# A change to a kernel

A Trainium2 kernel in raw Bass. Each change is traced through the code before it is run; then its result is given, and at the end why.

## The inputs

From the reference program:

~~~python
kernel_name = 'mk_flamingo_gated_d1_seqx_r4_e0b8fb'
~~~

The reference program's inputs, by name, type and shape:

~~~text
x: float32 [8, 512, 512]
ctx_2048: float32 [8, 1601, 512]
mask_BxS2_bk0: bool [8, 1601]
g_xattn: float32 [1]
g_ffn: float32 [1]
L0_ffn_w_gate: float32 [2048, 512]
L0_ffn_w_up: float32 [2048, 512]
L0_ffn_w_down: float32 [512, 2048]
~~~

## The kernel

This version passes the check below. Parts that the changes do not touch are left out, as marked.

~~~python
from contextlib import ExitStack
import concourse.bass as bass
from concourse import mybir
F32 = mybir.dt.float32
F32R = mybir.dt.float32r
BF16 = mybir.dt.bfloat16
I32 = mybir.dt.int32
U8 = mybir.dt.uint8
ALU = mybir.AluOpType
ACT = mybir.ActivationFunctionType
AX = mybir.AxisListType
NB = 8
NT = 4
T = NB * NT
D = 512
DC = D // 128
M = 1601
NS = 13
HEAD = M - 12 * 128
I = 2048
EPS = 1e-5
SCALE = float(D) ** -0.5
NEG = 1e30
MAGIC = 12582912.0
# ... lines 25 to 31 left out
class Queues:
# ... lines 33 to 36 left out
    def op(self, eng, fn, waits=(), inc=None, by=1):
        def run(e):
            for s, v in waits:
                if v > 0:
                    e.wait_ge(s.h, v)
            ins = fn(e)
            if inc is not None:
                ins.then_inc(inc.h, by)
        self.q[eng].append(run)
        if inc is not None:
            inc.n += by
    def plain(self, eng, fn):
        self.q[eng].append(fn)
    def begin(self, eng, j):
        def run(e):
            cm = e.If(self.live[eng] > j)
            cm.__enter__()
            self.open[eng].append(cm)
# ... lines 55 to 66 left out
def flamingo(nc, x, ctxt, mask, gx, gf, wg_d, wu_d, wd_d, ident_d, lower_d, slots_d, rows_d, out):
# ... lines 68 to 70 left out
    with ExitStack() as ctx:
        def sb(name, shape, dt):
            return ctx.enter_context(nc.sbuf_tensor(name, shape, dt))
        def sem(name):
            return Sem(ctx.enter_context(nc.semaphore(name)))
# ... lines 76 to 78 left out
        S = sb("S", [128, NS, 512], F32)
# ... lines 80 to 94 left out
        ident = sb("ident", [128, 128], F32)
        ones = sb("ones", [128, 128], F32)
        onesr = sb("onesr", [128, 2], F32R)
        mk = sb("mk", [104, 128], U8)
        fl = sb("fl", [104, 1], F32)
        slotc = sb("slotc", [128, NS], F32)
        mT = sb("mT", [128, NB, NS], F32)
        pf = sb("pf", [128, 2, NB, NS], F32)
        bias = sb("bias", [128, NB * NS], F32)
        rI = sb("rI", [1, NB * NS], I32)
        nI = sb("nI", [1, NB], I32)
# ... lines 106 to 112 stand in the diff
        nw = sb("nw", [128, 3, NT], F32)
        rst = sb("rst", [128, 3, NT], F32)
        nb = sb("nb", [128, 3, NT], F32)
        fo = sb("fo", [128, 2, NT], F32)
        wacc = sb("wacc", [128, 12], F32)
# ... lines 118 to 125 stand in the diff
        sg_ = sb("sg_", [128, T, 2], F32)
        hp = sb("hp", [128, T, 4], F32)
        hm = sb("hm", [128, T], F32)
        hs = sb("hs", [128, T], F32)
        hi = sb("hi", [128, T], F32)
        hf = sb("hf", [128, T], F32)
        magic = sb("magic", [128, 2], F32)
        tick = sb("tick", [128, 1], F32)
        P = ctx.enter_context(nc.psum_tensor("P", [128, 8, 512], F32))
        with ExitStack() as part:
            stw = part.enter_context(nc.sbuf_tensor("stw", [128, 2, 2048], F32))
            junk = part.enter_context(nc.sbuf_tensor("junk", [128, 2048], BF16))
        with ExitStack() as part:
            wd = part.enter_context(nc.sbuf_tensor("wd", [128, 16, D], BF16))
            hqT = part.enter_context(nc.sbuf_tensor("hqT", [128, 2, 16, 128], BF16))
        xTh, xTl = xT[:, 0], xT[:, 1]
# ... lines 142 to 148 stand in the diff
        mkf = Sf[0:104, 4736:4864]
        lower = Sf[0:104, 4864:5072]
# ... lines 151 to 156 stand in the diff
        c_in, c_mk0, c_mk, c_g = sem("c_in"), sem("c_mk0"), sem("c_mk"), sem("c_g")
        c_one = sem("c_one")
        c_v, c_pe = sem("c_v"), sem("c_pe")
# ... lines 160 to 166 stand in the diff
        s_kt, s_h, s_l = sem("s_kt"), sem("s_h"), sem("s_l")
        s_k1 = [sem(f"s_k1_{j}") for j in range(NS)]
        s_k2 = [sem(f"s_k2_{j}") for j in range(NS)]
        s_qk, s_ss, s_tt, s_mx = (sem(n) for n in ("s_qk", "s_ss", "s_tt", "s_mx"))
        s_bx, s_dg, s_bm = sem("s_bx"), sem("s_dg"), sem("s_bm")
        s_kc, s_kn, s_sub, s_ex, s_pc, s_p, s_pv = (
            sem(n) for n in ("s_kc", "s_kn", "s_sub", "s_ex", "s_pc", "s_p", "s_pv"))
        s_fi, s_fin, s_tk = sem("s_fi"), sem("s_fin"), sem("s_tk")
        b_v, b_xn, b_xi, b_xr, b_xq = (sem(n) for n in ("b_v", "b_xn", "b_xi", "b_xr", "b_xq"))
        b_xt = [sem(f"b_xt{i}") for i in range(2)]
        b_g, b_u, b_sg, b_hh, b_hp, b_hm, b_hr, b_hq = (
            sem(n) for n in ("b_g", "b_u", "b_sg", "b_hh", "b_hp", "b_hm", "b_hr", "b_hq"))
        b_ht = [sem(f"b_ht{i}") for i in range(2)]
        b_d, b_y = sem("b_d"), sem("b_y")
        s_out = [sem(f"s_out{b}") for b in range(NB)]
# ... lines 182 to 185 left out
        def load_x(b):
            waits = [(s_wq, 10)] if b == 2 else [(s_wq, 11)] if b == 3 else [(s_out[b - 4], 16 * NT)] if b >= 4 else []
            s = NT * b % RING
            op("sp", lambda e: e.dma_start(xr[:, s:s + NT, :], x_t[b]), waits=waits, inc=s_x[b], by=16)
        op("sp", lambda e: e.dma_start(ident[:, :], ident_d), inc=c_in, by=16)
        load_x(0)
        op("sp", lambda e: e.dma_start(lower[:, :], lower_d), inc=c_in, by=16)
        op("sp", lambda e: e.dma_start(slotc[:, :], slots_d), inc=c_in, by=16)
        op("sp", lambda e: e.dma_start(rowc[:, :], rows_d), inc=c_in, by=16)
        places = [stw[:, 0], stw[:, 1], h[:, 0], xr[:, 8:12, :].rearrange("p t d -> p (t d)"),
                  xr[:, 12:16, :].rearrange("p t d -> p (t d)"), h[:, 1]]
        def stage(k):
            return places[k % NW]
        def load_chunk(k):
            m, c = divmod(k, 4)
            dst = stage(k)
# ... lines 202 to 204 left out
            else:
                w = wd_d[128 * c:128 * c + 128, :]
            op("sp", lambda e: e.dma_start(dst, w), waits=[(s_wq, k - NW + 1)], inc=s_wl[k % NW], by=16)
        for k in range(NW):
            load_chunk(k)
# ... lines 210 to 261 stand in the diff
                e.wait_ge(c_tab.h, 1)
                Q.live[eng] = e.value_load(nI[0:1, b:b + 1], min_val=0, max_val=NS)
            Q.plain(eng, run)
        def fill(eng, sems, count):
            def run(e):
                e.drain().then_inc(sems[0].h, count)
                for s in sems[1:]:
                    e.sem_inc(s.h, count)
            Q.plain(eng, run)
# ... lines 271 to 273 left out
        def stats_end(r, used):
# ... lines 275 to 291 left out
            pn(lambda e: e.tensor_tensor(a, rst[:, r, :], mv[:, r, :, 0], ALU.mult))
            pn(lambda e: e.tensor_scalar(nb[:, r, :], a, -1.0, None, ALU.mult), inc=s_rs)
# ... lines 294 to 299 left out
        def stats2(b, t):
            stats_tile(NT * b + t, [(s_fin, NT * b + t + 1)])
            if t == NT - 1:
                ln2[b] = stats_end(1 + b % 2, [(b_xn, NT * (b - 1))])
        def weight_abs(k):
            op("act", lambda e: e.activation(junk[:, :], stage(k), ACT.Abs, accum_out=wacc[:, k:k + 1]),
               waits=[(s_wl[k % NW], 16 * (k // NW + 1)), (s_ab, s_ab.n)], inc=s_ab)
        def weight_scale(m):
            op("dve", lambda e: e.tensor_reduce(wsum[:, m:m + 1], wacc[:, 4 * m:4 * m + 4], AX.X, ALU.add),
               waits=[(s_ab, 4 * m + 4)], inc=s_ws)
            op("pool", lambda e: e.partition_all_reduce(wtot[:, m:m + 1], wsum[:, m:m + 1], 128,
                                                        bass.bass_isa.ReduceOp.add),
               waits=[(s_ws, m + 1)], inc=s_wa)
# ... lines 313 to 338 stand in the diff
                dst = wd[:, :, 128 * c:128 * c + 128]
            op("sp", lambda e: e.dma_start_transpose(dst, w), waits=[(s_wq, k + 1)], inc=turned(k)[0], by=16)
            if k + NW < 12:
                load_chunk(k + NW)
        def turn_blocks(src, bank, waits):
            def tr(e):
                for c in range(DC):
                    ins = e.transpose(P[:, bank, 128 * c:128 * c + 128], src[:, 128 * c:128 * c + 128], ident[:, :])
                return ins
            op("pe", tr, waits=waits + [(c_in, 64)], inc=s_kt)
        def split(bank, dst_h, dst_l, waits):
            ps = P[:, bank, :].rearrange("p (c n) -> p c n", c=DC)
            op("act", lambda e: e.activation(dst_h, ps, ACT.Copy), waits=[(s_kt, s_h.n + 1)] + waits, inc=s_h)
            op("dve", lambda e: e.tensor_tensor(dst_l, ps, dst_h.bitcast(F32), ALU.subtract),
               waits=[(s_h, s_h.n)], inc=s_l)
        def query_norm(b, t):
# ... lines 355 to 363 stand in the diff
            def run(e):
                for s in sems[j:high]:
                    if b:
                        e.wait_ge(s.h, 16 * b)
                    e.sem_inc(s.h, 16)
            Q.plain("sp", run)
        def load_rows(b, j, waits, s):
            def run(e):
                e.wait_ge(c_tab.h, 1)
                for w, v in waits:
                    if v > 0:
                        e.wait_ge(w.h, v)
                row = e.value_load(rI[0:1, NS * b + j:NS * b + j + 1], min_val=0, max_val=NB * M - 128)
                e.dma_start(kr[:, j % KR, :], ctx_rows[bass.ds(row, 128), :]).then_inc(s.h, 16)
            Q.plain("sp", run)
        def loads(b, low, high, waits, sems):
            load_live("sp", b)
            def one(j):
                load_rows(b, j, waits(j), sems[j])
            def tail(eng, j):
                if j < high:
                    fill_loads(sems, b, j, high)
# ... lines 386 to 398 left out
        def scores(b):
            n0 = NS * b
# ... lines 401 to 403 left out
            def turn(j):
                if j == 0:
                    at["k"] = s_kt.n
                waits = [(s_k1[j], 16 * (b + 1)), (s_l, at["k"] + max(j - 1, 0)), (b_y, NT * (b - 2))]
# ... lines 408 to 410 left out
            def parts(j):
                split(KTB[j % 2], kTh[:, j % 2], kTl[:, j % 2], [(s_qk, n0 + j - 1) if j >= 2 else (s_pv, n0)])
            def qk(j):
                base = at["k"]
                def run(e):
                    k = 0
                    for c in range(DC):
                        for kk, xx in ((kTh, xTh), (kTh, xTl), (kTl, xTh)):
                            ins = e.matmul(P[:, ST[j % 2], :], kk[:, j % 2, c, :], xx[:, c, :],
                                           start=(k == 0), stop=(k == 3 * DC - 1))
                            k += 1
                    return ins
                op("pe", run, waits=[(s_l, base + j + 1), (s_ss, n0 + max(j - 1, 0)), (s_fi, s_fi.n)], inc=s_qk)
            def store(j):
# ... lines 425 to 453 stand in the diff
                    fill(eng, sems, NS - j)
            def body(j):
                turn(j)
# ... lines 457 to 465 stand in the diff
                for e_ in engines:
# ... lines 467 to 485 stand in the diff
            def room(j):
                return [(s_kn, n0 + j - KR + 1) if j >= KR else (s_kt, seen)]
            def keys(j):
                op("act", lambda e: e.activation(kh[:, j % 2, :], kr[:, j % KR, :], ACT.Copy),
                   waits=[(s_k2[j], 16 * (b + 1)), (s_pv, n0 + j - 1) if j >= 2 else (s_qk, n0 + NS)], inc=s_kc)
                op("pool", lambda e: e.tensor_tensor(kl[:, j % 2, :], kr[:, j % KR, :], kh[:, j % 2, :].bitcast(F32),
                                                     ALU.subtract),
                   waits=[(s_kc, n0 + j + 1)], inc=s_kn)
            def sub(j):
                op("dve", lambda e: e.tensor_tensor(S[:, j, :], S[:, j, :], P[:, TB, :], ALU.subtract),
                   waits=[(s_bm, b + 1), (s_ss, n0 + j + 1)], inc=s_sub)
            def exp(j):
                op("act", lambda e: e.activation(S[:, j, :], S[:, j, :], ACT.Exp),
                   waits=[(s_sub, n0 + j + 1)], inc=s_ex)
            def parts(j):
                op("dve", lambda e: e.tensor_copy(ph[:, j % 2, :], S[:, j, :]),
                   waits=[(s_ex, n0 + j + 1), (s_pv, n0 + max(j - 1, 0))], inc=s_pc)
                op("dve", lambda e: e.tensor_tensor(pl[:, j % 2, :], S[:, j, :], ph[:, j % 2, :].bitcast(F32),
                                                    ALU.subtract),
                   waits=[(s_pc, n0 + j + 1)], inc=s_p)
            def pv(j):
                n = b_hh.n
                free = [(b_hh, n - 1), (b_hh, n - 1), (b_sg, n), (b_hh, n)] if n and j == 0 else [None] * NT
                for t in range(NT):
                    def run(e, t=t):
                        a, z = ph[:, j % 2, 128 * t:128 * t + 128], pl[:, j % 2, 128 * t:128 * t + 128]
                        for k, (w, v) in enumerate(((a, kh), (a, kl), (z, kh))):
                            ins = e.matmul(P[:, O[t], :], w, v[:, j % 2, :], start=(j == 0 and k == 0), stop=(k == 2),
                                           skip_group_check=True)
                            if k != 1:
                                ins = e.matmul(P[:, SUM, 2 * t:2 * t + 2], w, onesr[:, :],
                                               start=(j == 0 and k == 0 and t == 0), stop=(k == 2),
                                               skip_group_check=True)
# ... lines 519 to 525 stand in the diff
                if eng == "pe":
                    pv(j - 1)
                if j < NS:
                    fill(eng, sems[eng], NS - j)
            def body(j):
# ... lines 531 to 535 left out
            def others():
# ... lines 537 to 541 left out
                for s in (s_sub, s_pc, s_p, s_ex, s_kc, s_kn, s_pv):
                    s.n = n0 + NS
            return (lambda: loads(b, 0, KR, room, s_k2), lambda: keys(0), lambda: sub(0), lambda: exp(0),
                    lambda: parts(0), others)
        def silu_table(b):
            op("act", lambda e: e.activation(tick[:, :], ones[:, 0:1], ACT.Silu), waits=[(s_tk, b)], inc=s_tk)
        def readout(b):
            op("dve", lambda e: e.reciprocal(fo[:, 0, :], P[:, SUM, 0:2 * NT].rearrange("p (t a) -> p t a", a=2)[:, :, 0]),
               waits=[(s_pv, NS * (b + 1)), (s_fin, NT * b)], inc=s_fi)
            op("dve", lambda e: e.tensor_scalar(fo[:, 1, :], fo[:, 0, :], vld[:, b:b + 1], None, ALU.mult),
               waits=[(s_fi, s_fi.n)], inc=s_fi)
            for t in range(NT):
                op("dve", lambda e, t=t: e.scalar_tensor_tensor(
                    tile(NT * b + t), P[:, O[t], :], fo[:, 1, t:t + 1], tile(NT * b + t), ALU.mult, ALU.add),
                   waits=[(s_fi, s_fi.n)] if t == 0 else [], inc=s_fin)
        def pre_norm(i):
            b, t = divmod(i, NT)
            r = 1 + b % 2
            op("act", lambda e: e.activation(xn[:, i % 2, :], tile(i), ACT.Identity, bias=nb[:, r, t:t + 1],
                                             scale=rst[:, r, t:t + 1]),
               waits=[(s_rs, ln2[b]), (b_xq, i - 1)], inc=b_xn)
        def pre_max(i):
            op("dve", lambda e: e.tensor_reduce(am[:, i:i + 1], xn[:, i % 2, :], AX.X, ALU.max,
                                                apply_absolute_value=True),
               waits=[(b_xn, i + 1)], inc=b_v)
# ... lines 567 to 578 stand in the diff
            op("sp", lambda e: e.dma_start_transpose(xqT[:, i % 2], xq[:, :]),
               waits=[(b_xq, i + 1), (b_u, 4 * (i - 1))], inc=b_xt[i % 2], by=16)
        def gate_up(i, q, fin=0, turned=0):
            n = 4 * i + q
            for w, bank, s, m in ((wg, n % 2, b_g, 0), (wu, 2 + n % 2, b_u, 1)):
                def run(e, w=w, bank=bank):
                    for c in range(DC):
                        ins = e.matmul(P[:, bank, :], xqT[:, i % 2, c, :], w[:, 4 * q:4 * q + 4, c, :],
                                       start=(c == 0), stop=(c == DC - 1))
                    return ins
                waits = [(b_xt[i % 2], 16 * (i // 2 + 1)), (s_fin, fin and fin + 2 * q + m + 1), (s_l, turned)] + all_turned(m)
                waits.append((b_sg, n - 1) if m == 0 else (b_hh, n - 1))
                op("pe", run, waits=waits, inc=s)
        def silu(i, q):
            n = 4 * i + q
            op("act", lambda e: e.activation(sg[:, n % 2, :], P[:, n % 2, :], ACT.Silu, scale=sg_[:, i, 0:1]),
               waits=[(b_g, n + 1), (b_hh, n - 1), (b_xi, 2 * i + 2)], inc=b_sg)
        def hidden(i, q):
            n = 4 * i + q
            op("dve", lambda e: e.scalar_tensor_tensor(h[:, i % 2, 512 * q:512 * q + 512], P[:, 2 + n % 2, :],
                                                       sg_[:, i, 1:2], sg[:, n % 2, :], ALU.mult, ALU.mult),
               waits=[(b_u, n + 1), (b_sg, n + 1), (b_hq, 2 * (i - 1)), (s_wq, 12 if i else 9)], inc=b_hh)
        def hid_max(i, q):
            op("dve", lambda e: e.tensor_reduce(hp[:, i, q:q + 1], h[:, i % 2, 512 * q:512 * q + 512], AX.X, ALU.max,
                                                apply_absolute_value=True),
               waits=[(b_hh, 4 * i + q + 1)], inc=b_hp)
        def hid_scale(i):
            op("dve", lambda e: e.tensor_reduce(hm[:, i:i + 1], hp[:, i, :], AX.X, ALU.max),
               waits=[(b_hp, 4 * i + 4)], inc=b_hm)
# ... lines 608 to 618 stand in the diff
               waits=[(b_hr, 2 * i + a + 1)] + ([(b_ht[(i - 1) % 2], 16 * ((i - 1) // 2 + 1))] if i else []), inc=b_hq)
            if a == 1:
                op("sp", lambda e: e.dma_start_transpose(hqT[:, i % 2], hq[:, :]),
                   waits=[(b_hq, 2 * i + 2), (b_d, i - 1), (s_ab, 12)], inc=b_ht[i % 2], by=16)
        def bank(i):
            return KTB[0] if i % NT == NT - 1 and i // NT + 2 < NB else DB
        def down(i):
            def run(e):
                for c in range(16):
                    ins = e.matmul(P[:, bank(i), :], hqT[:, i % 2, c, :], wd[:, c, :], start=(c == 0), stop=(c == 15))
                return ins
            op("pe", run, waits=[(b_ht[i % 2], 16 * (i // 2 + 1)), (b_y, i), (s_l, s_l.n) if bank(i) == KTB[0] else (s_sub, s_sub.n)] + all_turned(2), inc=b_d)
        def finish(i):
            op("dve", lambda e: e.scalar_tensor_tensor(tile(i), P[:, bank(i), :], hf[:, i:i + 1], tile(i), ALU.mult, ALU.add),
               waits=[(b_d, i + 1)], inc=b_y)
# ... lines 634 to 678 stand in the diff
        pre_cast(0)
        pre_norm(1)
# ... lines 681 to 686 stand in the diff
            live = i < T
            att = live and b < NB
            more = live and c < NB
            if att and t == 0:
                k_load, k_turn, k_parts, k_others = scores(b)
                k_load()
            if att and t == 1:
                v_load, v_keys, v_sub, v_exp, v_parts, v_others = values(b)
                v_load()
            for q in range(4):
                if live:
# ... lines 698 to 718 stand in the diff
                        hid_round(i - 1, 1)
                    elif q <= 2:
# ... lines 721 to 741 stand in the diff
                        stats2(b, 2 * q)
                        stats2(b, 2 * q + 1)
                    if more and (t, q) in ((2, 1), (3, 0), (3, 2)):
                        query_norm(c, 1 + ((2, 1), (3, 0), (3, 2)).index((t, q)))
                    if more and (t, q) in ((3, 0), (3, 2)):
# ... lines 747 to 777 stand in the diff
                load_x(g + 3)
        def end(e):
            for s in s_out:
                e.wait_ge(s.h, 16 * NT)
        Q.plain("sp", end)
        block = ctx.enter_context(nc.Block())
        def play(name):
            def run(e):
                for f in Q.q[name]:
                    f(e)
            return run
# ... lines 789 to 793 left out
def kernel(x, ctx_2048, mask_BxS2_bk0, g_xattn, g_ffn, L0_ffn_w_gate, L0_ffn_w_up, L0_ffn_w_down):
# ... lines 795 to 799 left out
    lower = np.zeros((104, 2, NB, NS), np.float32)
# ... lines 801 to 818 left out
~~~

## The check

Each version is built for the chip and then run in the instruction-level simulator with its race detector on. The run must end, and the outputs must be finite and agree with the reference within bounds. A version can fail by a data race, a semaphore race, a deadlock, NaN or inf, wrong values, a read of memory that it has not written, or a refusal by the build. The simulator fills memory that was never written with NaN and refuses most reads of bytes that still belong to an earlier tile.

## Change 1, to the kernel above

~~~diff
--- before.py
+++ after.py
@@ -106,7 +106,7 @@
         vld = sb("vld", [128, NB], F32)
         g2 = sb("g2", [1, 2], F32)
         tg = sb("tg", [128, 2], F32)
-        mx = sb("mx", [128, NB, NT, NS], F32)
+        mrun = sb("mrun", [128, 512], F32)
         bmx = sb("bmx", [128, NT], F32)
         bst = sb("bst", [128, NT, 6], F32)
         mv = sb("mv", [128, 3, NT, 2], F32)
@@ -118,8 +118,7 @@
         wsum = sb("wsum", [128, 3], F32)
         wtot = sb("wtot", [128, 3], F32)
         ws = sb("ws", [128, 3], F32)
-        thr = sb("thr", [128, 3, 2], F32)
-        cw = sb("cw", [128, 3], F32)
+        winv = sb("winv", [128, 3], F32)
         am = sb("am", [128, T], F32)
         xs = sb("xs", [128, T], F32)
         xi = sb("xi", [128, T], F32)
@@ -142,7 +141,7 @@
         kTh = kh[:, :, :].rearrange("p r (c n) -> p r c n", c=DC)
         kTl = kl[:, :, :].rearrange("p r (c n) -> p r c n", c=DC)
         Sf = S[:, :, :].rearrange("p a b -> p (a b)")
-        E = Sf[:, 0:NB * NS * NS].rearrange("p (b j c) -> p b j c", b=NB, j=NS)
+        E = Sf[0:1, 0:NB * NS * NS].rearrange("p (b j c) -> p b j c", b=NB, j=NS)
         EM = Sf[:, 1536:1536 + NB * NS * NS].rearrange("p (b j c) -> p b j c", b=NB, j=NS)
         ER = Sf[0:1, 3072:3072 + NB * NS * NS].rearrange("p (b j c) -> p b j c", b=NB, j=NS)
         fb = Sf[0:104, 4608:4736]
@@ -151,6 +150,7 @@
         rowc = Sf[0:1, 5072:5176]
         rS = Sf[0:1, 5176:5280]
         mS = Sf[:, 5280:5384]
+        pm = Sf[:, 5384:5488].rearrange("p (b c) -> p b c", b=NB)
         O = [0, 2, 1, 3]
         ST, TB, SUM, DB = [5, 7], 6, 7, 6
         QT, KTB = [5, 7], [4, 3]
@@ -160,7 +160,8 @@
         c_tab, c_tg = sem("c_tab"), sem("c_tg")
         s_x = [sem(f"s_x{b}") for b in range(NB)]
         s_wl = [sem(f"s_wl{c}") for c in range(NW)]
-        s_ab, s_ws, s_wa, s_wq, s_vw = (sem(n) for n in ("s_ab", "s_ws", "s_wa", "s_wq", "s_vw"))
+        s_ab, s_ws, s_wa, s_wr, s_wm, s_wq, s_vw = (
+            sem(n) for n in ("s_ab", "s_ws", "s_wa", "s_wr", "s_wm", "s_wq", "s_vw"))
         s_wt = [[sem(f"s_wt{m}{r}") for r in range(2)] for m in range(3)]
         s_st_, s_pn, s_rs = sem("s_st_"), sem("s_pn"), sem("s_rs")
         s_xn = sem("s_xn")
@@ -210,52 +211,45 @@
         load_x(1)
         op("pool", lambda e: e.memset(mk[:, :], 0), inc=c_mk0)
         op("pool", lambda e: e.memset(ones[:, :], 1.0), inc=c_one)
-        op("pool", lambda e: e.memset(mx[:, :, :, :], -3e38), inc=c_one)
         op("pool", lambda e: e.memset(magic[:, 0:1], MAGIC), inc=c_one)
         op("pool", lambda e: e.memset(magic[:, 1:2], -MAGIC), inc=c_one)
-        for b in range(NB):
-            op("act", lambda e, b=b: e.dma_start(
-                mk[12 * b:12 * b + 12, :], mask[b, HEAD:M].rearrange("(c m) -> c m", m=128)),
-               waits=[(c_mk0, 1)] if b == 0 else [], inc=c_mk, by=16)
+        op("act", lambda e: e.dma_start(mk[0:96, :],
+                                        mask[:, HEAD:M].rearrange("b (c m) -> b c m", m=128)),
+           waits=[(c_mk0, 1)], inc=c_mk, by=16)
         op("act", lambda e: e.dma_start(mk[96:104, 0:HEAD], mask[:, 0:HEAD]), inc=c_mk, by=16)
         op("act", lambda e: e.dma_start(g2[:, 0:1], gx.rearrange("(a n) -> a n", a=1)), inc=c_g, by=16)
         op("act", lambda e: e.dma_start(g2[:, 1:2], gf.rearrange("(a n) -> a n", a=1)), inc=c_g, by=16)
+        def slots(p):
+            return slotc[0:p, :].unsqueeze(1).unsqueeze(3).broadcast_to([p, NB, NS, NS])
         def tables():
             def dv(fn, waits=()):
                 op("dve", fn, waits=list(waits) + [(c_v, c_v.n)], inc=c_v)
-            dv(lambda e: e.tensor_copy(mkf[:, :], mk[:, :]), [(c_mk, 144)])
+            dv(lambda e: e.tensor_copy(mkf[:, :], mk[:, :]), [(c_mk, 32)])
             dv(lambda e: e.tensor_reduce(fl[:, :], mkf[:, :], AX.X, ALU.max))
             dv(lambda e: e.tensor_scalar(fb, ones[0:104, :], fl[:, 0:1], None, ALU.mult), [(c_one, 1)])
-            op("pe", lambda e: e.transpose(P[:, TB, 0:104], mkf[:, :], ident[0:104, 0:104]),
+            op("pe", lambda e: e.transpose(P[:, 2, 0:104], mkf[:, :], ident[0:104, 0:104]),
                waits=[(c_v, 3), (c_in, 64)], inc=c_pe)
-            op("pe", lambda e: e.matmul(P[:, 5, 0:208], fb, lower[:, :], start=True, stop=True), inc=c_pe)
-            op("pe", lambda e: e.matmul(P[:, 7, 0:2], ones[0:1, :], g2[:, :], start=True, stop=True),
+            op("pe", lambda e: e.matmul(P[:, 0, 0:208], fb, lower[:, :], start=True, stop=True), inc=c_pe)
+            op("pe", lambda e: e.matmul(P[:, 1, 0:2], ones[0:1, :], g2[:, :], start=True, stop=True),
                waits=[(c_g, 32)], inc=c_pe)
-            op("act", lambda e: e.activation(tg[:, :], P[:, 7, 0:2], ACT.Tanh), waits=[(c_pe, 3)], inc=c_tg)
+            op("act", lambda e: e.activation(tg[:, :], P[:, 1, 0:2], ACT.Tanh), waits=[(c_pe, 3)], inc=c_tg)
             op("act", lambda e: e.activation(onesr[:, :], ones[:, 0:2], ACT.Copy), waits=[(c_one, 1)], inc=c_tg)
-            dv(lambda e: e.tensor_copy(mT[:, :, 0:12], P[:, TB, 0:96].rearrange("p (b c) -> p b c", b=NB)), [(c_pe, 1)])
-            dv(lambda e: e.tensor_copy(mT[:, :, 12], P[:, TB, 96:104]))
-            dv(lambda e: e.tensor_copy(pf[:, :, :, :], P[:, 5, 0:208].rearrange("p (a b c) -> p a b c", a=2, b=NB)),
+            dv(lambda e: e.tensor_copy(mT[:, :, 0:12], P[:, 2, 0:96].rearrange("p (b c) -> p b c", b=NB)), [(c_pe, 1)])
+            dv(lambda e: e.tensor_copy(mT[:, :, 12], P[:, 2, 96:104]))
+            dv(lambda e: e.tensor_copy(pf[:, :, :, :], P[:, 0, 0:208].rearrange("p (a b c) -> p a b c", a=2, b=NB)),
                [(c_pe, 2)])
             dv(lambda e: e.tensor_scalar(vld[:, :], pf[:, 0, :, 12], 1.0, tg[:, 0:1], ALU.min, ALU.mult), [(c_tg, 1)])
             dv(lambda e: e.tensor_copy(nI[:, :], pf[0:1, 0, :, 12]))
             dv(lambda e: e.tensor_tensor(pf[:, 0], pf[:, 0], pf[:, 1], ALU.mult))
-            for b in range(NB):
-                op("dve", lambda e, b=b: e.tensor_tensor(
-                    E[:, b], pf[:, 0, b, :].unsqueeze(1).broadcast_to([128, NS, NS]),
-                    slotc[:, :].unsqueeze(2).broadcast_to([128, NS, NS]), ALU.is_equal),
-                   waits=[(c_v, c_v.n)] if b == 0 else [], inc=c_v)
-            for b in range(NB):
-                op("dve", lambda e, b=b: e.tensor_tensor(
-                    EM[:, b], E[:, b], mT[:, b, :].unsqueeze(1).broadcast_to([128, NS, NS]), ALU.mult),
-                   waits=[(c_v, c_v.n)] if b == 0 else [], inc=c_v)
-            for b in range(NB):
-                op("dve", lambda e, b=b: e.tensor_tensor(
-                    ER[:, b], E[0:1, b],
-                    rowc[:, NS * b:NS * b + NS].unsqueeze(1).broadcast_to([1, NS, NS]), ALU.mult), inc=c_v)
+            dv(lambda e: e.tensor_tensor(pm, pf[:, 0], mT[:, :, :], ALU.mult))
+            dv(lambda e: e.tensor_tensor(EM, pm.unsqueeze(2).broadcast_to([128, NB, NS, NS]), slots(128), ALU.is_equal))
             dv(lambda e: e.tensor_reduce(mS[:, :], EM.rearrange("p b j c -> p (b j) c"), AX.X, ALU.add))
+            dv(lambda e: e.tensor_scalar(bias[:, :], mS[:, :], 1.0, NEG, ALU.subtract, ALU.mult))
+            dv(lambda e: e.tensor_tensor(E, pf[0:1, 0].unsqueeze(2).broadcast_to([1, NB, NS, NS]), slots(1),
+                                         ALU.is_equal))
+            dv(lambda e: e.tensor_tensor(ER, E, rowc.rearrange("p (b c) -> p b c", b=NB).unsqueeze(2)
+                                         .broadcast_to([1, NB, NS, NS]), ALU.mult))
             dv(lambda e: e.tensor_reduce(rS[:, :], ER.rearrange("p b j c -> p (b j) c"), AX.X, ALU.add))
-            dv(lambda e: e.tensor_scalar(bias[:, :], mS[:, :], 1.0, NEG, ALU.subtract, ALU.mult))
             op("dve", lambda e: e.tensor_copy(rI[:, :], rS[:, :]), waits=[(c_v, c_v.n)], inc=c_tab)
         def load_live(eng, b):
             def run(e):
@@ -313,26 +307,25 @@
         def weight_thresholds(m):
             op("dve", lambda e: e.tensor_scalar(ws[:, m:m + 1], wtot[:, m:m + 1], 2.0 ** -20, EPS, ALU.mult, ALU.add),
                waits=[(s_wa, m + 1)], inc=s_vw)
-            op("dve", lambda e: e.tensor_scalar(thr[:, m, 0:1], ws[:, m:m + 1], 0.5, None, ALU.mult),
-               waits=[(s_vw, s_vw.n)], inc=s_vw)
-            op("dve", lambda e: e.tensor_scalar(thr[:, m, 1:2], ws[:, m:m + 1], -0.5, None, ALU.mult), inc=s_vw)
-            if m < 2:
-                op("dve", lambda e: e.tensor_scalar(cw[:, m:m + 1], ws[:, m:m + 1], -1.0, None, ALU.mult), inc=s_vw)
-            else:
-                op("dve", lambda e: e.tensor_scalar(cw[:, m:m + 1], ws[:, m:m + 1], tg[:, 1:2], -1.0, ALU.mult, ALU.mult),
-                   waits=[(c_tg, 1)], inc=s_vw)
+            op("dve", lambda e: e.reciprocal(winv[:, m:m + 1], ws[:, m:m + 1]), waits=[(s_vw, s_vw.n)], inc=s_vw)
+            if m == 2:
+                op("dve", lambda e: e.tensor_scalar(ws[:, 2:3], ws[:, 2:3], tg[:, 1:2], None, ALU.mult),
+                   waits=[(c_tg, 1), (s_vw, s_vw.n)], inc=s_vw)
         def turned(k):
             m, c = divmod(k, 4)
             return s_wt[m][c % 2], 16 * (c // 2 + 1)
         def all_turned(m):
             return [turned(4 * m + 2), turned(4 * m + 3)]
+        def weight_round(k):
+            op("act", lambda e: e.activation(stage(k), stage(k), ACT.Identity, bias=magic[:, 0:1],
+                                             scale=winv[:, k // 4:k // 4 + 1]),
+               waits=[(s_vw, s_vw.n), (c_one, 3), (s_ab, k + 1)], inc=s_wr)
         def weight_quant(k):
             m, c = divmod(k, 4)
             w = wqn[:, k % 2, :]
-            op("dve", lambda e: e.tensor_scalar(w, stage(k), thr[:, m, 0:1], None, ALU.is_gt),
-               waits=[(s_vw, s_vw.n)] + ([turned(k - 2)] if k >= 2 else []), inc=s_vw)
-            op("dve", lambda e: e.scalar_tensor_tensor(w, stage(k), thr[:, m, 1:2], w, ALU.is_lt, ALU.subtract),
-               waits=[(s_vw, s_vw.n)], inc=s_wq)
+            op("dve", lambda e: e.tensor_scalar(w, stage(k), MAGIC, -1.0, ALU.subtract, ALU.max),
+               waits=[(s_wr, k + 1)] + ([turned(k - 2)] if k >= 2 else []), inc=s_wm)
+            op("dve", lambda e: e.tensor_scalar(w, w, 1.0, None, ALU.min), waits=[(s_wm, k + 1)], inc=s_wq)
             if m < 2:
                 dst = (wg, wu)[m][:, 4 * c:4 * c + 4].rearrange("p t c i -> p (t c) i")
             else:
@@ -355,9 +348,9 @@
             op("act", lambda e: e.activation(xa[:, :], tile(NT * b + t), ACT.Identity, bias=nb[:, 0, t:t + 1],
                                              scale=rst[:, 0, t:t + 1]),
                waits=[(s_rs, ln1[b]), (s_kt, s_kt.n)], inc=s_xn)
-        def query_turn(b, t):
+        def query_turn(b, t, fi=0):
             turn_blocks(xa[:, :], QT[t % 2], [(s_xn, s_xn.n), (s_l, s_kt.n - 1 if t else s_kt.n), (s_ss, NS * b),
-                                              (s_fi, 2 * b if t % 2 else 0)])
+                                              (s_fi, fi)])
         def query_split(b, t):
             split(QT[t % 2], xTh[:, :, 128 * t:128 * t + 128], xTl[:, :, 128 * t:128 * t + 128], [(s_qk, NS * b)])
         def fill_loads(sems, b, j, high):
@@ -425,29 +418,21 @@
                 op("act", lambda e: e.activation(S[:, j, :], P[:, ST[j % 2], :], ACT.Identity,
                                                  bias=bias[:, n0 + j:n0 + j + 1], scale=SCALE),
                    waits=[(s_qk, n0 + j + 1), (s_p, n0), (c_tab, 1)], inc=s_ss)
-            def tr(j):
-                def run(e):
-                    for t in range(NT):
-                        ins = e.transpose(P[:, TB, 128 * t:128 * t + 128], S[:, j, 128 * t:128 * t + 128], ident[:, :])
-                    return ins
-                op("pe", run, waits=[(s_ss, n0 + j + 1), (s_mx, n0 + j), (s_sub, n0), (b_y, b_d.n)], inc=s_tt)
             def peak(j):
-                op("dve", lambda e: e.tensor_reduce(mx[:, b, :, j], P[:, TB, :].rearrange("p (t m) -> p t m", t=NT),
-                                                    AX.X, ALU.max),
-                   waits=[(s_tt, n0 + j + 1), (c_one, 2)], inc=s_mx)
+                if j == 0:
+                    op("dve", lambda e: e.tensor_copy(mrun[:, :], S[:, 0, :]),
+                       waits=[(s_ss, n0 + 1), (s_tt, b)], inc=s_mx)
+                else:
+                    op("dve", lambda e: e.tensor_tensor(mrun[:, :], mrun[:, :], S[:, j, :], ALU.max),
+                       waits=[(s_ss, n0 + j + 1), (s_mx, n0 + j)], inc=s_mx)
             def tail(eng, j):
                 if eng == "pe":
                     qk(j - 1)
-                    if j >= 2:
-                        tr(j - 2)
-                    tr(j - 1)
-                    sems = [s_kt, s_qk, s_tt]
+                    sems = [s_kt, s_qk]
                 elif eng == "act":
                     store(j - 1)
                     sems = [s_h, s_ss]
                 elif eng == "dve":
-                    if j >= 2:
-                        peak(j - 2)
                     peak(j - 1)
                     sems = [s_l, s_mx]
                 if j < NS:
@@ -457,9 +442,7 @@
                 parts(j)
                 qk(j - 1)
                 store(j - 1)
-                if j >= 2:
-                    tr(j - 2)
-                    peak(j - 2)
+                peak(j - 1)
             def others():
                 loads(b, KR, NS, room, s_k1)
                 engines = ("pe", "act", "dve")
@@ -467,19 +450,25 @@
                     load_live(e_, b)
                 nest(engines, body, tail)
                 s_kt.n = s_h.n = s_l.n = at["k"] + NS
-                for s in (s_qk, s_ss, s_tt, s_mx):
+                for s in (s_qk, s_ss, s_mx):
                     s.n = n0 + NS
             return lambda: loads(b, 0, KR, room, s_k1), lambda: turn(0), lambda: parts(0), others
         def peaks(b):
-            op("dve", lambda e: e.tensor_reduce(bmx[:, :], mx[:, b, :, :], AX.X, ALU.max),
-               waits=[(s_mx, NS * (b + 1)), (s_dg, b)], inc=s_bx)
+            def tr(e):
+                for t in range(NT):
+                    ins = e.transpose(P[:, TB, 128 * t:128 * t + 128], mrun[:, 128 * t:128 * t + 128], ident[:, :])
+                return ins
+            op("pe", tr, waits=[(s_mx, NS * (b + 1)), (s_sub, NS * b), (b_y, b_d.n)], inc=s_tt)
+        def peaks_find(b):
+            op("dve", lambda e: e.tensor_reduce(bmx[:, :], P[:, TB, :].rearrange("p (t m) -> p t m", t=NT),
+                                                AX.X, ALU.max), waits=[(s_tt, b + 1), (s_dg, b)], inc=s_bx)
             op("pool", lambda e: e.tensor_tensor(dg[:, :, :], ident[:, :].unsqueeze(1).broadcast_to([128, NT, 128]),
                                                  bmx[:, :].unsqueeze(2).broadcast_to([128, NT, 128]), ALU.mult),
                waits=[(s_bx, b + 1), (s_bm, b), (c_in, 64)], inc=s_dg)
         def peaks_spread(b):
             op("pe", lambda e: e.matmul(P[:, TB, :], ones[:, :], dg[:, :, :].rearrange("p t n -> p (t n)"),
                                         start=True, stop=True),
-               waits=[(s_dg, b + 1), (c_one, 1), (b_y, b_d.n)], inc=s_bm)
+               waits=[(s_dg, b + 1), (c_one, 1)], inc=s_bm)
         def values(b):
             n0 = NS * b
             seen = s_kt.n
@@ -519,7 +508,7 @@
                         return ins
                     waits = [free[t]] if free[t] else []
                     if t == 0:
-                        waits += [(s_p, n0 + j + 1), (s_kn, n0 + j + 1), (s_fin, NT * b), (s_ss, n0 + NS), (c_tg, 2)]
+                        waits += [(s_p, n0 + j + 1), (s_kn, n0 + j + 1), (s_fin, NT * b), (s_ss, n0 + NS), (c_tg, 2), (s_l, s_l.n)]
                     op("pe", run, waits=waits, inc=s_pv if t == NT - 1 else None)
             def tail(eng, j):
                 sems = {"dve": [s_sub, s_pc, s_p], "act": [s_kc, s_ex], "pool": [s_kn], "pe": [s_pv]}
@@ -567,12 +556,12 @@
             op("dve", lambda e: e.tensor_scalar(xs[:, i:i + 1], am[:, i:i + 1], 1.0 / 127.0, EPS, ALU.mult, ALU.add),
                waits=[(b_v, b_v.n)], inc=b_v)
             op("dve", lambda e: e.reciprocal(xi[:, i:i + 1], xs[:, i:i + 1]), waits=[(b_v, b_v.n)], inc=b_xi)
-            op("dve", lambda e: e.tensor_scalar(sg_[:, i, :], cw[:, 0:2], xs[:, i:i + 1], None, ALU.mult),
+            op("dve", lambda e: e.tensor_scalar(sg_[:, i, :], ws[:, 0:2], xs[:, i:i + 1], None, ALU.mult),
                waits=[(s_vw, s_vw.n)], inc=b_xi)
         def pre_round(i):
             op("act", lambda e: e.activation(xn[:, i % 2, :], xn[:, i % 2, :], ACT.Identity, bias=magic[:, 0:1],
                                              scale=xi[:, i:i + 1]),
-               waits=[(b_xi, 2 * i + 2), (c_one, 4)], inc=b_xr)
+               waits=[(b_xi, 2 * i + 2), (c_one, 3)], inc=b_xr)
         def pre_cast(i):
             op("dve", lambda e: e.tensor_scalar(xq[:, :], xn[:, i % 2, :], MAGIC, None, ALU.subtract),
                waits=[(b_xr, i + 1)] + ([(b_xt[(i - 1) % 2], 16 * ((i - 1) // 2 + 1))] if i else []), inc=b_xq)
@@ -608,11 +597,11 @@
             op("dve", lambda e: e.tensor_scalar(hs[:, i:i + 1], hm[:, i:i + 1], 1.0 / 127.0, EPS, ALU.mult, ALU.add),
                waits=[(b_hm, b_hm.n)], inc=b_hm)
             op("dve", lambda e: e.reciprocal(hi[:, i:i + 1], hs[:, i:i + 1]), waits=[(b_hm, b_hm.n)], inc=b_hm)
-            op("dve", lambda e: e.tensor_scalar(hf[:, i:i + 1], hs[:, i:i + 1], cw[:, 2:3], None, ALU.mult), inc=b_hm)
+            op("dve", lambda e: e.tensor_scalar(hf[:, i:i + 1], hs[:, i:i + 1], ws[:, 2:3], None, ALU.mult), inc=b_hm)
         def hid_round(i, a):
             v = h[:, i % 2, 1024 * a:1024 * a + 1024]
             op("act", lambda e: e.activation(v, v, ACT.Identity, bias=magic[:, 0:1], scale=hi[:, i:i + 1]),
-               waits=[(b_hm, 4 * i + 4), (c_one, 4)], inc=b_hr)
+               waits=[(b_hm, 4 * i + 4), (c_one, 3)], inc=b_hr)
         def hid_cast(i, a):
             op("act", lambda e: e.activation(hq[:, 1024 * a:1024 * a + 1024], h[:, i % 2, 1024 * a:1024 * a + 1024],
                                              ACT.Identity, bias=magic[:, 1:2]),
@@ -634,45 +623,57 @@
             op("sp", lambda e: e.dma_start(out_t[i], tile(i)), waits=[(b_y, i + 1)], inc=s_out[i // NT], by=16)
         for t in range(NT):
             stats1(0, t)
+        tables()
         for t in range(NT):
             query_norm(0, t)
             query_turn(0, t)
+            weight_abs(t)
             query_split(0, t)
-        tables()
-        for k in range(4):
-            weight_abs(k)
         weight_scale(0)
         k_load, k_turn, k_parts, k_others = scores(0)
         k_load()
         k_turn()
         k_parts()
+        weight_thresholds(0)
+        for k in (0, 1):
+            weight_round(k)
+            weight_quant(k)
         k_others()
-        weight_thresholds(0)
-        weight_quant(0)
-        weight_quant(1)
         weight_abs(4)
         weight_abs(5)
-        peaks(0)
-        peaks_spread(0)
-        for step in values(0):
-            step()
-        weight_quant(2)
-        weight_quant(3)
-        silu_table(0)
-        for k in (6, 7):
-            weight_abs(k)
-        weight_scale(1)
-        readout(0)
-        for t in range(NT):
-            stats2(0, t)
         for t in range(NT):
             stats1(1, t)
-        weight_thresholds(1)
+        peaks(0)
+        peaks_find(0)
+        for k in (2, 3):
+            weight_round(k)
+            weight_quant(k)
+        peaks_spread(0)
         for t in range(NT):
-            weight_quant(4 + t)
             query_norm(1, t)
             query_turn(1, t)
             query_split(1, t)
+        v_load, v_keys, v_sub, v_exp, v_parts, v_others = values(0)
+        v_load()
+        v_keys()
+        v_sub()
+        v_exp()
+        v_parts()
+        weight_abs(6)
+        weight_abs(7)
+        weight_scale(1)
+        v_others()
+        silu_table(0)
+        readout(0)
+        weight_thresholds(1)
+        for k in (4, 5):
+            weight_round(k)
+            weight_quant(k)
+        for t in range(NT):
+            stats2(0, t)
+        for k in (6, 7):
+            weight_round(k)
+            weight_quant(k)
         pre_norm(0)
         pre_max(0)
         pre_round(0)
@@ -681,6 +682,9 @@
         for k in range(8, 12):
             weight_abs(k)
         weight_scale(2)
+        weight_thresholds(2)
+        weight_round(8)
+        weight_quant(8)
         for i in range(T + 2):
             g, t = divmod(i, NT)
             b, c = g + 1, g + 2
@@ -698,21 +702,23 @@
                     gate_up(i, q, NT * b if att and t == 2 and q < 2 else 0, s_l.n if att and (t, q) == (1, 1) else 0)
                 if att and (t, q) == (0, 0):
                     k_turn()
+                if att and (t, q) == (1, 0):
+                    peaks(b)
                 if att and (t, q) == (1, 2):
                     peaks_spread(b)
                 if more and (t, q) in ((2, 3), (3, 1), (3, 3)):
-                    query_turn(c, 1 + ((2, 3), (3, 1), (3, 3)).index((t, q)))
+                    query_turn(c, 1 + ((2, 3), (3, 1), (3, 3)).index((t, q)), 2 * c)
                 if live:
                     silu(i, q)
-                if i == 0:
-                    if q == 0:
-                        weight_thresholds(2)
+                if i == 0 and q:
+                    weight_round(8 + q)
                     weight_quant(8 + q)
-                    if 1 <= q <= 2:
+                    if q <= 2:
                         load_x(1 + q)
                 if live:
                     hidden(i, q)
-                if i + 1 < T and q == 1:
+                fresh = att and t == 3
+                if i + 1 < T and q == 1 + fresh:
                     pre_round(i + 1)
                 if 1 <= i <= T:
                     if q == 0:
@@ -721,21 +727,25 @@
                         hid_cast(i - 1, q - 1)
                 if live and q:
                     hid_max(i, q - 1)
-                if i + 1 < T:
-                    if q == 0:
-                        pre_max(i + 1)
+                if fresh and q == 0:
+                    pre_norm(i + 1)
+                if i + 1 < T and q == fresh:
+                    pre_max(i + 1)
                 if i >= 3 and q == 1 and late:
                     finish(i - 3)
-                if i + 1 < T and q == 1:
+                if i + 1 < T and q == 1 + fresh:
                     pre_cast(i + 1)
+                if more and (t, q) == (2, 0):
+                    query_split(c, 0)
                 if att:
                     if (t, q) == (0, 1):
                         k_parts()
                     if more and t == (g == 0):
                         stats1(c, q)
                     if (t, q) == (1, 0):
-                        peaks(b)
                         v_keys()
+                    if (t, q) == (1, 1):
+                        peaks_find(b)
                     if (t, q) == (1, 3):
                         v_sub()
                     if t == 2 and q < 2:
@@ -747,31 +757,27 @@
                         query_split(c, 1 + q // 2)
             if i >= 2:
                 down(i - 2)
+            if att and t == 1:
+                if more:
+                    query_norm(c, 0)
+                v_exp()
+                v_parts()
+                v_others()
+                if more:
+                    query_turn(c, 0)
+                silu_table(b)
+                readout(b)
             if live:
-                if att and t == 1:
-                    v_exp()
-                    v_parts()
                 hid_max(i, 3)
                 hid_scale(i)
-                if i + 2 < T and not (att and t == 1):
+                hid_round(i, 0)
+                if i + 2 < T and not (att and t == 2):
                     pre_norm(i + 2)
-                hid_round(i, 0)
             late = not (att and t == 0) and i < T + 1
             if i >= 2 and not late:
                 finish(i - 2)
             if att and t == 0:
                 k_others()
-            if att and t == 1:
-                pre_norm(i + 2)
-                if more:
-                    query_norm(c, 0)
-                v_others()
-                if more:
-                    query_turn(c, 0)
-                readout(b)
-                silu_table(b)
-                if more:
-                    query_split(c, 0)
             if more and t == 3:
                 query_split(c, 3)
             if t == 2 and g >= 1 and g + 3 < NB:
~~~

### Trace

1. Hunks in order.
- Buffers: `mx` becomes `mrun` [128,512]; `thr` and `cw` go, `winv` comes. `E` keeps partition 0 only, and `pm` sits at Sf 5384:5488.
- Semaphores: `s_wr` and `s_wm` are added.
- Startup: the memset of `mx` goes and `c_one` ends at 3. Eight mask DMAs become one, so `c_mk` ends at 32.
- `tables`: PE results move from banks 6, 5, 7 to banks 2, 0, 1, and the equality products become batched 4-D operations.
- Weights: round on ACT, clamp on DVE, with a positive scale in `ws`.
- `query_turn` takes `fi`. Per-slot transposes go; `peak` keeps a running max; `peaks` splits into PE and `peaks_find`.
- `pv` gains `(s_l, s_l.n)`. The prologue and main loop are reordered.

2. Space: `mrun` adds 2048 bytes per partition and `mx` frees 8*4*13*4 = 1664. `thr`, `cw` and `winv` change by -24, -12, +12. Net growth is 360 bytes. Inside Sf (6656 elements), E ends at 1352, EM spans 1536..2888, ER 3072..4424, and `fb` starts at 4608. `pm` starts where `mS` ends, so nothing overlaps.

3. Mask DMA: the destination `mk[0:96, :]` is [96,128] and the source is [8,12,128]. Element counts agree at 12288, and the row order 12*b+c matches the old loop. The destination steps partitions in dim 0 only, as the Trainium skill's SBUF page demands. Ranks differ; whether the builder accepts that does not show in the printed lines. Two DMAs of 16 give 32, the awaited total. The memset is ordered by `(c_mk0, 1)`.

4. Table algebra: `pf[:, 0]` after its product is a slot number or 0. `pm` is that times the mask bit, so `pm == slot` equals the old `E*mT`, provided slots start at 1; the old E needed that too, since unflagged chunks carry 0. `slots(p)` is [p,NB,NS,NS] varying along j, and `pm.unsqueeze(2)` varies along b and c, the old orientation. Each operand has three free dimensions; the skill's scalar-operand page lists the instruction as three 3-D patterns, and its SBUF page gives a 4-D tensor layout. The DVE chain waits on `c_v.n` each time, and `bias` precedes `c_tab`.

5. Banks in `tables`: could banks 0, 1, 2 still be read when `pv` or `gate_up` writes them? The first `pv` waits `(c_tg, 2)`, covering the tanh read of bank 1, and `(s_p, ...)`, raised by DVE long after it read banks 2 and 0. `query_turn(0, t)` uses banks 5 and 7, no longer touched by tables. Closed.

6. Counts: `c_one` is 1 for ones, then 2 and 3 for the magic columns. All waits of 4 became 3, and the `(c_one, 2)` wait left with the old peak.

7. Weight path, k=0: `weight_round(0)` waits `s_vw` (winv ready) and `(s_ab, 1)`, so the abs read precedes the in-place write. DVE waits `(s_wr, 1)`, computes `max(v-MAGIC,-1)`, then after `(s_wm, 1)` takes min 1. The result is clamp(round(w/ws)), positive sign, matched by `sg_` and `hf` reading `ws`. For m=2, the tg multiply waits for the reciprocal's `s_vw`.
`hf` has no `s_vw` wait: is `ws[:, 2]` finished? `weight_quant(8)` on DVE waits `(s_wr, 9)`, and round 8 waited for the final `s_vw`. Closed.

8. Stage reuse: stages 6 and 7 are `stw`, overlapped by `wd`. Transpose 8 waits `(s_wq, 9)`, after `s_wm` 7 and 8, hence after both reads. `hqT` over `junk` waits `(s_ab, 12)`. Chunk 8 is in `h[:, 0]`; `hidden(0, q)` waits `s_wq` 9, and later tiles wait 12 for chunk 11 in `h[:, 1]`. At i=0, q=1 handles chunk 9 then `load_x(2)` (wait 10); q=2 handles 10 then `load_x(3)` (wait 11). The last, q=3, handles 11. SP order has no backward wait.

9. Running max, batch b. Slot 0 copies S after `(s_ss, n0+1)` and `(s_tt, b)`; `s_tt` now rises once per batch, so b means the previous transposes have read `mrun`. Slot 5 waits `s_ss` n0+6 and `s_mx` n0+5. The last live slot runs in `tail`, then `fill` drains and lifts `s_mx` to n0+13. Is `mrun` unwritten with few live slots? `body(j)` and `tail(j)` process j-1, and `turn(0)` and `parts(0)` are outside the nest, which suggests slot 0 always runs; the body of `nest` is left out. Dead slots contribute nothing, like the old -3e38.

10. Counter bookkeeping: `s_tt` left both the PE fill list and the reset loop, consistent with one increment per batch. S is altered by `sub` only after `s_bm`, itself after `s_mx`, so no peak read is overtaken.

11. Bank 6: `peaks(b)` waits `s_sub` 13b (previous reads) and `b_y` at `b_d.n` (all issued downs consumed). `peaks_find` reads, Pool builds `dg`, and `peaks_spread` waits `s_dg`. No `down` is issued between (1,0) and (1,2), so dropping `b_y` is harmless. The following down at t=1 is tile 4(g-1)+3, where g+1 = b < NB selects bank 4, leaving bank 6 alone.

12. Query turns before `values(0)`: banks 5 and 7 wait `(s_ss, 13)`. SUM is also bank 7; does `pv` overwrite an unsplit query? The new `(s_l, s_l.n)` makes the first tile of every `pv` wait for all splits. With `fi=0` in the prologue, no SUM data exists yet. In the loop `2 * c` equals the readout total of batch b. `query_turn(c, 0)` uses bank 5, which `pv` never touches.

13. Loop shifts: `pre_norm(i+2)` is skipped at t=2 and done as `pre_norm(i+1)` at (3,0). Its `ln2[b]` was set at (2,1). Then max at q=1, round and cast at q=2, before `gate_up(i+1, 0)`. At t=1, tile 4g+3 is normalized after `hid_round`, waiting on a cast already issued. Each tile is normalized once, in order, including the last group, where `fresh` is false.

14. Deadlock at t=1: `v_others` now precedes `hid_max(i, 3)`. `pv` waits only for `b_hh` and `b_sg`, already issued in the q loop; `readout` follows `pv`; `query_split(c, 0)` at (2,0) follows its turn and comes before turn 1 at (2,3). `stats1(1)` before `stats2(0)` matches the loop's existing interleaving. No cycle appears.

15. Weighing: no race or count error shows. The residual risks are the builder's treatment of the [96,128] against [8,12,128] DMA and of the three-free-dimension operands. The riskiest new access is `pv` into SUM bank 7 after the moved query turns, closed by `(s_l, s_l.n)`. The forecast is a pass.

Verdict before the run: it passes the check (chance of passing: 82 in 100).

### Result

The version passed the check.

## Why change 1 passed

A near version failed with a data race:

~~~text
PsumBankConflict: PSUM bank conflict (core 0): PE WRITE(P) and the earlier DVE READ(P) both use PSUM bank 5, partitions 0-31, and nothing orders them: the earlier instruction is DVE instruction #14 and engine PE is only synchronized with DVE instructions through #11.
Prior Instruction I-12021 : DVE TensorCopy wait:S[c_v]>=5 out=[dt.float32@pf_set:[[208, 128], [1, 208]]] in=[dt.float32@P_set+2560:[[4096, 128], [1, 208]]]  update:S[c_v]++1
[cut]
~~~

From that version to this one:

~~~diff
--- before.py
+++ after.py
@@ -228,14 +228,14 @@
             dv(lambda e: e.tensor_reduce(fl[:, :], mkf[:, :], AX.X, ALU.max))
             dv(lambda e: e.tensor_scalar(fb, ones[0:104, :], fl[:, 0:1], None, ALU.mult), [(c_one, 1)])
-            op("pe", lambda e: e.transpose(P[:, TB, 0:104], mkf[:, :], ident[0:104, 0:104]),
+            op("pe", lambda e: e.transpose(P[:, 2, 0:104], mkf[:, :], ident[0:104, 0:104]),
                waits=[(c_v, 3), (c_in, 64)], inc=c_pe)
-            op("pe", lambda e: e.matmul(P[:, 5, 0:208], fb, lower[:, :], start=True, stop=True), inc=c_pe)
-            op("pe", lambda e: e.matmul(P[:, 7, 0:2], ones[0:1, :], g2[:, :], start=True, stop=True),
+            op("pe", lambda e: e.matmul(P[:, 0, 0:208], fb, lower[:, :], start=True, stop=True), inc=c_pe)
+            op("pe", lambda e: e.matmul(P[:, 1, 0:2], ones[0:1, :], g2[:, :], start=True, stop=True),
                waits=[(c_g, 32)], inc=c_pe)
-            op("act", lambda e: e.activation(tg[:, :], P[:, 7, 0:2], ACT.Tanh), waits=[(c_pe, 3)], inc=c_tg)
+            op("act", lambda e: e.activation(tg[:, :], P[:, 1, 0:2], ACT.Tanh), waits=[(c_pe, 3)], inc=c_tg)
             op("act", lambda e: e.activation(onesr[:, :], ones[:, 0:2], ACT.Copy), waits=[(c_one, 1)], inc=c_tg)
-            dv(lambda e: e.tensor_copy(mT[:, :, 0:12], P[:, TB, 0:96].rearrange("p (b c) -> p b c", b=NB)), [(c_pe, 1)])
-            dv(lambda e: e.tensor_copy(mT[:, :, 12], P[:, TB, 96:104]))
-            dv(lambda e: e.tensor_copy(pf[:, :, :, :], P[:, 5, 0:208].rearrange("p (a b c) -> p a b c", a=2, b=NB)),
+            dv(lambda e: e.tensor_copy(mT[:, :, 0:12], P[:, 2, 0:96].rearrange("p (b c) -> p b c", b=NB)), [(c_pe, 1)])
+            dv(lambda e: e.tensor_copy(mT[:, :, 12], P[:, 2, 96:104]))
+            dv(lambda e: e.tensor_copy(pf[:, :, :, :], P[:, 0, 0:208].rearrange("p (a b c) -> p a b c", a=2, b=NB)),
                [(c_pe, 2)])
             dv(lambda e: e.tensor_scalar(vld[:, :], pf[:, 0, :, 12], 1.0, tg[:, 0:1], ALU.min, ALU.mult), [(c_tg, 1)])
~~~

The change moves `tables()` ahead of the first `query_turn(0, t)`, so PE can transpose queries while DVE is still building the tables. `query_turn(0, 0)` writes bank 5 (`QT = [5, 7]`), and its waits lead back through `s_xn` and `s_rs` only to the statistics. PE's latest sync with DVE is `(c_v, 3)`, the `fb` write.

The near version left the flag product in bank 5. Its message names the DVE copy at `P_set+2560`, which is 5*512, with output `pf_set` and wait `c_v>=5`. It is DVE #14, while PE is synchronized only through #11. The two `mT` copies lie between. The message does not name the PE write; it is likely `query_turn(0, 0)`.

In the kernel before the change, `tables()` came after the turns, and the next bank 5 write, `qk(0)`, waited for an `s_l` raised by DVE behind that copy.

Here `P[:, 0, 0:208]`, `P[:, 1, 0:2]` and `P[:, 2, 0:104]` use banks that PE next writes in `pv`, whose `(s_p, n0 + j + 1)` and `(c_tg, 2)` cover the DVE reads and the tanh. The rule is stated by the message, and the Trainium skill's PSUM page says to guard by bank and quadrant.

The trace in hindsight. The forecast was right. Step 5 decided it: it asked who still reads the table banks, closed banks 0 and 2 with `s_p` and bank 1 with `(c_tg, 2)`, and noted that the turns' banks 5 and 7 are "no longer touched by tables". It did not spell out that the reordering alone would race in bank 5. Step 14's "`pv` waits only for `b_hh` and `b_sg`" holds only for the counters of the feed-forward stream: `pv` also waits for `s_p`, `s_kn`, `s_fin`, `s_ss`, `c_tg` and `s_l`, so as written it is too narrow, though its conclusion stands. Step 8 assumed the address overlap of `wd` and `hqT` with `stw` and `junk`, and step 9 inferred from the left-out `nest` that slot 0 always runs. The pass settles, for the build and simulator, step 3's doubt about the [96,128] against [8,12,128] DMA and step 4's about the operands with three free dimensions. Chip behaviour: not run.

To carry over. When setup work that uses PSUM scratch is moved ahead of the first PE writes, compare its banks with those writes and check that their waits cover the last scratch read, not just the scratch's inputs.
